# A change to a kernel

A Trainium2 kernel in raw Bass. Each change is traced through the code before it is run; then its result is given, and at the end why.

## The inputs

From the reference program:

~~~python
kernel_name = 'mk_flamingo_gated_d1_seqx_r4_dd8f09'
~~~

The reference program's inputs, by name, type and shape:

~~~text
x: float32 [8, 256, 256]
ctx_1024: float32 [8, 120, 256]
g_xattn: float32 [1]
g_ffn: float32 [1]
L0_xattn_Wq: float32 [256, 16, 16]
L0_xattn_Wk: float32 [256, 4, 16]
L0_xattn_Wv: float32 [256, 4, 16]
L0_xattn_Wo: float32 [16, 256]
L0_ffn_gate_w: float32 [8, 256]
L0_ffn_gate_up_proj: float32 [8, 2048, 256]
L0_ffn_down_proj: float32 [8, 256, 1024]
~~~

## The kernel

This version passes the check below. Parts that the changes do not touch are left out, as marked.

~~~python
from contextlib import ExitStack
import numpy as np
import concourse.bass as bass
from concourse import mybir
F32 = mybir.dt.float32
F32R = mybir.dt.float32r
BF16 = mybir.dt.bfloat16
I32 = mybir.dt.int32
U32 = mybir.dt.uint32
ALU = mybir.AluOpType
ACT = mybir.ActivationFunctionType
AX = mybir.AxisListType
P = 128
B, S, D = 8, 256, 256
A = 120
KVH, GROUPS, HD = 4, 4, 16
E, I = 8, 1024
T = B * S
NT = T // P
TB = S // P
KC = D // P
HR = 2 * HD
EPS = 1e-5
LEAD = 2
NBLK = (2 * T + LEAD * P + E * (P - 1)) // P
NCOL = NBLK + 5
FULL = 2 * T // P
PAIRS = (FULL - LEAD) // 2
HALF = I // 2
JH = HALF // P
GU = KC * 2 * I
DN = (I // P) * D
RING = 4
CODES = 8 * (E - 2) + 7
PIECE = GU // 2
PIECES_GU = GU // PIECE
CHUNK = 512
assert DN == PIECE
CAP = T + P
SLOTS = E * CAP // P
BEGINS = SLOTS + 2
META = E
XW = D + E + 2
RSTD, SHIFT = E, E + 1
KEEP = 16
SETS = ((0, 1), (2, 3), (4, 5), (6,), (7,))
KEYS = ((0, 1), (1, 4), (4, 8))
SET_OF = {b: g for g, s in enumerate(SETS) for b in s}
ENDS = {s[-1]: g for g, s in enumerate(SETS)}
NS = len(SETS)
LEAD_SET = 1
assert E * (P - 1) + LEAD * P < CAP and FULL % 2 == 0 and LEAD == 2
PAIR = KVH // 2
RANK_AT = KVH * A
QUAD = P // KVH
assert HD + E <= QUAD and A < P
INV_AT = D + E
PICKS = 2 * TB
DEPTH = 4
WOG_AT = 160
CONSTS = {}
# ... lines 62 to 70 left out
NCONST = _const_columns()
NKV = 2 * KC * P + KC * KVH * HD + KC * E + 2
NWQ = KC * GROUPS * P
def build_program(nc, x_d, xT_d, ctx_d, kvw_d, wq_d, wo_d, woT_d, gu_d, dn_d, const_d, out_d):
    rows_d = nc.dram_tensor("rows_scratch", (T + P, XW), F32, kind="Internal").ap()
    ctx = ExitStack()
    with ctx:
        def sb(name, shape, dt=F32):
            return ctx.enter_context(nc.sbuf_tensor(name, shape, dt))
        def sem(name):
            return ctx.enter_context(nc.semaphore(name))
# ... lines 82 to 91 left out
        ones = sb("ones", [P, P])
# ... lines 93 to 127 left out
        chosen = sb("chosen", [P, NT + 1, E], BF16)
        before_bf = sb("before_bf", [P, P], BF16)
        hole_bf = sb("hole_bf", [P, 1, E], BF16)
        hole = sb("hole", [P, 1])
        token_lead = sb("token_lead", [P, LEAD], I32)
        lead_expert = sb("lead_expert", [P, 1], I32)
        first_silu = sb("first_silu", [P, 1])
        ones_bf = sb("ones_bf", [P, P], BF16)
        base_bf = sb("base_bf", [P, 1, E], BF16)
        slot_i = sb("slot_i", [P, 2, NT, 2], I32)
        slot_f = sb("slot_f", [P, 2, NT, 2])
        slot, place = slot_f[:, 0, :, :], slot_f[:, 1, :, :]
        value = sb("value", [P, NT, 2])
# ... lines 141 to 176 left out
        late = xT_all[:, :, :].rearrange("p k n -> p (k n)")
# ... lines 178 to 195 left out
        misc = ctx.enter_context(nc.psum_tensor("misc", [P, 512], F32))
        qbank = ctx.enter_context(nc.psum_tensor("qbank", [P, 512], F32))
        sc = ctx.enter_context(nc.psum_tensor("sc", [P, TB, 512], F32))
        pT = ctx.enter_context(nc.psum_tensor("pT", [P, TB, 512], F32))
        att = ctx.enter_context(nc.psum_tensor("att", [P, TB, 512], F32))
        bank = [misc[:, :], qbank[:, :]] + [sc[:, i, :] for i in range(TB)] + [pT[:, i, :] for i in range(TB)] + [att[:, i, :] for i in range(TB)]
        o_ps, rden_ps = misc[:, 0:S], misc[:, S:2 * S]
        def score_ps(j, hh):
            at = (PAIR * j + hh % PAIR) * A
            return sc[:, hh // PAIR, at:at + A]
        inv_ps = att[:, 0, INV_AT:INV_AT + BEGINS]
        tab_ps = att[0:1, 1, D:D + 5 * NCOL]
        assert D + 5 * NCOL <= 512 - 3 * E
        count_ps = sc[:, 1, RANK_AT:RANK_AT + E]
        lead_inv_ps = qbank[:, 0:BEGINS]
        last_inv_ps = att[:, 1, 0:BEGINS]
        rank_ps = sc[:, 0, RANK_AT:RANK_AT + 4 * E].rearrange("p (t e) -> p t e", e=E)
        last_rank_ps = att[:, 1, 512 - 3 * E:512].rearrange("p (t e) -> p t e", e=E)
        def c(name, n=P):
            a, b = CONSTS[name]
            return const[0:n, a:b]
        ident = c("ident")
        const_in, masks_in, wkv_in, wq_in, wo_in, woT_in = (
            sem(n) for n in ("const_in", "masks_in", "wkv_in", "wq_in", "wo_in", "woT_in"))
# ... lines 220 to 234 left out
        chosen_ready, rank_psum, slot_ready, value_ready, gap_ready, odds_ready, row_ready = (
            sem(n) for n in ("chosen_ready", "rank_psum", "slot_ready", "value_ready", "gap_ready", "odds_ready",
                             "row_ready"))
        hits_ready, last_hits, upto_ready, inverted, token_at_ready, rows_out, rows_filler, out_init, zero_out = (
            sem(n) for n in ("hits_ready", "last_hits", "upto_ready", "inverted", "token_at_ready", "rows_out", "rows_filler",
                             "out_init", "zero_out"))
        rows_tabled, tab_psum, tables_ready, all_landed = (
            sem(n) for n in ("rows_tabled", "tab_psum", "tables_ready", "all_landed"))
# ... lines 243 to 246 left out
        w_hi, w_lo, w_lo_first = sem("w_hi"), sem("w_lo"), sem("w_lo_first")
        x_loaded = [sem(f"x_loaded{p}") for p in range(2)]
# ... lines 249 to 251 left out
        x_staged, xT_made, xT_hi, xT_split = (sem(n) for n in ("x_staged", "xT_made", "xT_hi", "xT_split"))
# ... lines 253 to 255 left out
        def x_bank(s):
            return bank[4 + s] if isinstance(s, int) and s < LEAD else bank[7]
        def gu_part(where, part, col, n):
            flat = gu[:, :, :, :].rearrange("p s q n -> p (s q n)")
            return flat[:, bass.ds(where * (2 * GU) + (part * GU + col), n)]
        def dn_part(where, part, col, n):
            flat = dn[:, :, :, :].rearrange("p s q n -> p (s q n)")
            return flat[:, bass.ds(where * (2 * DN) + (part * DN + col), n)]
        def piece_of(where, part, p):
            return gu_part(where, part, p * PIECE, PIECE) if p < 2 else dn_part(where, part, 0, DN)
        def chunk_of(part, p, n):
            if p < 2:
                return gu[:, 0, part, p * PIECE + n * CHUNK:p * PIECE + (n + 1) * CHUNK]
            return dn[:, 0, part, n * CHUNK:(n + 1) * CHUNK]
        def rank_bank(g):
            return last_rank_ps if g == NS - 1 else rank_ps
        def tiles_of(g):
            return TB * SETS[g][0], TB * (SETS[g][-1] + 1)
        x_v = x_d[0:T, :].rearrange("(t p) d -> p t d", p=P)
        SPAN = 2 * S
        EARLY_CONST = CONSTS["before"][0]
        def load_xT(eng, g):
            eng.dma_start(xT_all[:, :, SPAN * g:SPAN * (g + 1)], xT_d[:, :, SPAN * g:SPAN * (g + 1)])\
               .then_inc(xT_in[g], 16)
        def load_x(eng, b):
            eng.dma_start(x[:, TB * b:TB * b + TB, :], x_v[:, TB * b:TB * b + TB, :]).then_inc(x_in[b], 16)
        @block.sync
        def _(sp):
            sp.dma_start(kvw[:, :], kvw_d).then_inc(wkv_in, 16)
            sp.dma_start(heads[:, :], wq_d).then_inc(wq_in, 16)
            load_xT(sp, 0)
            load_x(sp, 0)
            load_x(sp, 1)
            load_xT(sp, 1)
            def load_piece(q):
                e, p = divmod(q, 3)
                if e >= 1:
                    sp.wait_ge(w_lo, q - 2)
                src = gu_d[e][:, p * PIECE:(p + 1) * PIECE] if p < 2 else dn_d[e]
                sp.dma_start(wraw[:, p * PIECE:(p + 1) * PIECE], src).then_inc(w_in[p], 16)
            load_x(sp, 2)
            load_x(sp, 3)
            sp.dma_start(const[:, EARLY_CONST:NCONST], const_d[:, EARLY_CONST:NCONST]).then_inc(masks_in, 16)
            load_piece(0)
            load_xT(sp, 2)
# ... lines 301 to 306 left out
            load_x(sp, 7)
            sp.dma_start(out_d[0:P, :], x_d[T:T + P, 0:D]).then_inc(zero_out, 16)
            sp.dma_start(rows_d[0:P, :], x_d[T:T + P, :]).then_inc(rows_filler, 16)
            out_v = out_d[P:P + T, :].rearrange("(t p) d -> p t d", p=P)
            rows_v = rows_d[P:P + T, :].rearrange("(t p) d -> p t d", p=P)
            def store_rows(g):
                a, z = TB * SETS[g][0], TB * (SETS[g][-1] + 1)
                sp.wait_ge(row_ready, g + 1)
                sp.wait_ge(rstd2_ready, z if g < NS - 2 else 2 * B)
                sp.dma_start(rows_v[:, a:z, :], x[:, a:z, :]).then_inc(lead_rows_out if g <= LEAD_SET else rows_out, 16)
            for b in range(B):
                if b - 2 in ENDS:
                    store_rows(ENDS[b - 2])
                sp.wait_ge(x2_ready, b + 1)
                sp.dma_start(out_v[:, TB * b:TB * b + TB, :], x[:, TB * b:TB * b + TB, 0:D]).then_inc(out_init, 16)
                if 3 <= b <= 4:
                    load_piece(b)
            store_rows(NS - 2)
            store_rows(NS - 1)
            for q in range(5, 3 * E):
                load_piece(q)
            sp.wait_ge(out_init, 16 * B)
            sp.wait_ge(zero_out, 16)
            sp.wait_ge(all_landed, 1)
            sp.wait_ge(loads_ended, 1)
        @block.gpsimd
        def _(pool):
            nc.gpsimd.memset(ones[:, :], 1.0).then_inc(fills, 1)
            nc.gpsimd.memset(ones_bf[:, :], 1.0).then_inc(fills, 1)
            nc.gpsimd.memset(expo[:, :], -0.5).then_inc(fills, 1)
# ... lines 337 to 344 left out
            def split_low(e, p):
                pool.wait_ge(w_hi, 3 * e + (p + 1))
                where = e & 1
                nc.gpsimd.tensor_tensor(piece_of(where, 1, p), wraw[:, p * PIECE:(p + 1) * PIECE],
                                        piece_of(where, 0, p), ALU.subtract).then_inc(w_lo, 1)
            def split_low_first(p, a=0, z=PIECE // CHUNK):
                pool.wait_ge(w_hi, p + 1)
                for n in range(a, z):
                    nc.gpsimd.tensor_tensor(chunk_of(1, p, n), wraw[:, p * PIECE + n * CHUNK:p * PIECE + (n + 1) * CHUNK],
                                            chunk_of(0, p, n), ALU.subtract).then_inc(w_lo_first, 1)
            n_step = [0]
            def power(var, b, n, out, sig):
# ... lines 357 to 361 left out
            def score_scale(b, n):
                pool.wait_ge(moments1, TB * (b + n))
                power(mv, b, n, rs[:, TB * b:TB * (b + n)], rs_ready)
            def second_norm(g):
                a, n = SETS[g][0], len(SETS[g])
                pool.wait_ge(moments2, TB * (a + n))
                rstd = x[:, TB * a:TB * (a + n), D + RSTD]
                power(mv2, a, n, rstd, rstd2_ready)
                pool.wait_ge(rstd2_ready, 2 * a + n)
                tmp = mean_rstd[:, g % 2, 0:TB * n]
                n_step[0] += 1
                nc.gpsimd.tensor_tensor(tmp, mv2[:, TB * a:TB * (a + n), 0], rstd, ALU.mult).then_inc(pool_step, 1)
                pool.wait_ge(pool_step, n_step[0])
                nc.gpsimd.tensor_scalar(x[:, TB * a:TB * (a + n), D + SHIFT], tmp, -1.0, None, ALU.mult)\
                  .then_inc(rstd2_ready, n)
            def last_rstds():
                a, n = SETS[NS - 2][0], 2
                pool.wait_ge(moments2, TB * (a + n))
                pool.wait_ge(rstd2_ready, 2 * a)
                power(mv2, a, n, x[:, TB * a:TB * (a + n), D + RSTD], rstd2_ready)
            def share_out(g):
                a, z = tiles_of(g)
                n = z - a
                pool.wait_ge(chosen_ready, g + 1)
                pool.wait_ge(odds_ready, g + 1)
                if g >= 1:
                    pool.wait_ge(row_ready, g)
                n_step[0] += 1
                nc.gpsimd.tensor_tensor(wpart[:, 0:n, :, :], pick[:, a:z, :, :],
                                        odds[:, a:z, :].rearrange("p t (k o) -> p t k o", o=1).broadcast_to([P, n, 2, E]),
                                        ALU.mult).then_inc(pool_step, 1)
                pool.wait_ge(pool_step, n_step[0])
                nc.gpsimd.tensor_tensor(x[:, a:z, D:D + E], wpart[:, 0:n, 0, :], wpart[:, 0:n, 1, :], ALU.add)\
                  .then_inc(row_ready, 1)
            def place_values(g):
                a, z = tiles_of(g)
                pool.wait_ge(slot_ready, g + 1)
                nc.gpsimd.tensor_tensor(
                    value[:, a:z, :], c("token")[:, a:z].rearrange("p (t o) -> p t o", o=1).broadcast_to([P, z - a, 2]),
                    place[:, a:z, :], ALU.subtract).then_inc(value_ready, 1)
                pool.wait_ge(value_ready, g + 1)
            def mark_places(b):
                if b >= DEPTH:
                    pool.wait_ge(inverted, b - DEPTH + 1)
                for i in range(PICKS):
                    t, k = TB * b + i // 2, i % 2
                    ins = nc.gpsimd.tensor_scalar(at_place[b % DEPTH][:, i, :], c("place"), place[:, t, k:k + 1],
                                                  value[:, t, k:k + 1], ALU.is_equal, ALU.mult)
                ins.then_inc(hits_ready, 1)
            def column(s):
                return pool.value_load(tab[0:1, 4, bass.ds(s, 1)], min_val=0, max_val=SLOTS - 1)
            def keep_index(into, s, i):
                nc.gpsimd.tensor_copy(into[:, i:i + 1], token_at[:, bass.ds(column(s), 1)]).then_inc(index_kept, 1)
            def gather(s, q, index, ready=T):
                if not isinstance(s, int) or s >= 2:
# ... lines 417 to 419 left out
                nc.gpsimd.indirect_dma_start(out=xg[:, q, :], out_offset=None, in_=rows_d[0:P + ready, :],
                                             in_offset=bass.IndirectOffsetOnAxis(ap=index, axis=0)).then_inc(x_loaded[q], 16)
            def gather_lead():
                pool.wait_ge(lead_ready, 1)
                pool.wait_ge(rows_filler, 16)
                pool.wait_ge(lead_rows_out, 16 * (LEAD_SET + 1))
                for s in range(LEAD):
                    gather(s, s % 2, token_lead[:, s:s + 1], ready=S * (SETS[LEAD_SET][-1] + 1))
            score_scale(0, 1)
            score_scale(1, 1)
            score_scale(2, 2)
            pool.wait_ge(masks_in, 16)
            split_low_first(0)
            for t in range(1, B + 1):
                if t in (2, 4):
                    score_scale(t + 2, 2)
                if t == B:
                    place_values(NS - 2)
                    last_rstds()
                    share_out(NS - 2)
                elif t == B - 1:
                    place_values(NS - 3)
                    for b in SETS[NS - 3]:
                        mark_places(b)
                    share_out(NS - 3)
                elif t - 2 in ENDS:
                    place_values(ENDS[t - 2])
                    for b in SETS[ENDS[t - 2]]:
                        mark_places(b)
                    share_out(ENDS[t - 2])
                    if ENDS[t - 2] == LEAD_SET:
                        split_low_first(2, 0, 2)
                        gather_lead()
                        split_low_first(2, 2, 4)
                        pool.wait_ge(w_lo_first, 3 * (PIECE // CHUNK))
                        pool.sem_inc(w_lo, 1)
                if t - 1 in ENDS and t < B - 1:
                    second_norm(ENDS[t - 1])
                if t == 1:
                    split_low_first(1)
                if t == 4:
                    pool.wait_ge(w_lo_first, 2 * (PIECE // CHUNK))
                    pool.sem_inc(w_lo, 2)
            share_out(NS - 1)
# ... lines 464 to 469 left out
            def middle_piece(s):
                v = pool.value_load(tab[0:1, 1, bass.ds(s, 1)], min_val=0, max_val=CODES)
                with pool.If(v > 0):
                    split_low((v >> 3) + 1, 1)
            def end_pieces(s):
                v = pool.value_load(tab[0:1, 2, bass.ds(s, 1)], min_val=0, max_val=CODES)
                with pool.If(v > 0):
                    for p in range(3):
                        with pool.If((v & (1 << p)) > 0):
                            split_low((v >> 3) + 1, p)
            def step(s, r, lead=False):
                if not lead:
                    middle_piece(s)
                pool.wait_ge(index_kept, s * 2 + 3)
                here, ahead = (r + 1) % RING, (r + 2) % RING
                scatter(s - 1, r, index_out[:, r:r + 1])
                gather(s + 4, here % 2, index_in[:, here:here + 1])
                keep_index(index_out, s, here)
                keep_index(index_in, s + 5, ahead)
                if lead:
                    split_low(1, 1)
                    split_low(1, 2)
                else:
                    end_pieces(s)
                pool.wait_ge(y_added, 16 * s)
                pool.sem_inc(y_free, 1)
# ... lines 496 to 498 left out
            pool.wait_ge(index_kept, 2)
            pool.wait_ge(rows_out, 16 * (NS - 1 - LEAD_SET))
            gather(LEAD, LEAD % 2, index_in[:, LEAD:LEAD + 1])
            pool.wait_ge(tables_ready, 1)
# ... lines 503 to 514 left out
            SURE = (FULL - 1) // RING
# ... lines 516 to 526 left out
            ROUNDS = (NBLK - 1) // RING
# ... lines 528 to 538 left out
        def _(act):
            def load_ctx(g):
                a, z = KEYS[g][0] * A, KEYS[g][1] * A
                act.dma_start(ctxT[:, :, a:z], ctx_d[:, :, a:z]).then_inc(ctx_in[g], 16)
# ... lines 543 to 550 left out
            def split_high(e, p):
                act.wait_ge(w_in[p], (e + 1) * 16)
                where = e & 1
                nc.scalar.activation(piece_of(where, 0, p), wraw[:, p * PIECE:(p + 1) * PIECE],
                                     ACT.Copy).then_inc(w_hi, 1)
# ... lines 556 to 572 left out
            def copy_shares(b):
                act.wait_ge(rden_psum, b + 1)
                if b >= 1:
                    act.wait_ge(oT_ready, b)
                nc.scalar.activation(rdenT[:, :], rden_ps, ACT.Copy).then_inc(rden_copied, 1)
            def copy_v(n, b0, b1, src):
                act.wait_ge(v_psum, n)
                act.wait_ge(fills, 4)
                nc.scalar.activation(v[:, b0:b1, :, 0:HD].rearrange("a b h d -> a (b h) d"),
                                     src.rearrange("a (n d) -> a n d", d=HD), ACT.Copy).then_inc(v_ready, 1)
# ... lines 583 to 590 left out
            def second_odds(g):
                act.wait_ge(gap_ready, g + 1)
                act.wait_ge(rstd2_ready, 2 * SETS[g][0] + len(SETS[g]) if g < NS - 2 else 2 * SETS[NS - 2][0] + 2)
                for t in range(TB * SETS[g][0], TB * (SETS[g][-1] + 1)):
                    ins = nc.scalar.activation(odds[:, t, :], gaps[:, t, :], ACT.Exp, scale=x[:, t, D + RSTD:D + RSTD + 1])
                ins.then_inc(odds_ready, 1)
            def stage(s, q):
                act.wait_ge(x_loaded[q], 16 * ((s >> 1) + 1))
                nc.scalar.activation(xs[:, :], xg[:, q, 0:D], ACT.Identity, scale=xg[:, q, D + RSTD:D + RSTD + 1],
                                     bias=xg[:, q, D + SHIFT:D + SHIFT + 1]).then_inc(x_staged, 1)
                nc.scalar.activation(meta[:, bass.ds((s & (KEEP - 1)) * META, META)], xg[:, q, D:D + META], ACT.Copy)\
                  .then_inc(weights_kept, 1)
            def x_high(s, par):
                act.wait_ge(xT_made, s + 1)
                nc.scalar.activation(xT[:, par, 0, :, :].rearrange("p c t -> p (c t)"), x_bank(s)[:, 0:D],
                                     ACT.Copy).then_inc(xT_hi, 1)
# ... lines 607 to 632 left out
            def gate(s, hf):
                act.wait_ge(gu_made, 2 * s + hf + 1)
                if not isinstance(s, int) or s >= 1:
                    act.wait_ge(h_made, 2 * s + hf - 1)
                nc.scalar.activation(silu[:, hf, :], bank[2 * hf][:, :], ACT.Silu).then_inc(silu_made, 1)
            def h_high(s, hf):
                act.wait_ge(hT_made, 2 * s + hf + 1)
                nc.scalar.activation(hT[:, hf, 0, :], bank[4 + hf][:, :], ACT.Copy).then_inc(hT_hi, 1)
            def middle_piece(s):
                v = act.value_load(tab[0:1, 1, bass.ds(s, 1)], min_val=0, max_val=CODES)
                with act.If(v > 0):
                    split_high((v >> 3) + 1, 1)
            def end_pieces(s):
                v = act.value_load(tab[0:1, 2, bass.ds(s, 1)], min_val=0, max_val=CODES)
                with act.If(v > 0):
                    if not isinstance(s, int) or s >= 1:
                        act.wait_ge(y_made, s)
                    for p in range(3):
                        with act.If((v & (1 << p)) > 0):
                            split_high((v >> 3) + 1, p)
            def step(s, par):
                gate(s, 0)
                h_high(s - 1, 1)
                x_high(s + 1, 1 - par)
                stage(s + 2, par)
                middle_piece(s)
                gate(s, 1)
                h_high(s, 0)
                end_pieces(s)
            nc.scalar.activation(first_silu[:, :], ones[:, 0:1], ACT.Silu)
            gate(0, 0)
            gate(0, 1)
            h_high(0, 0)
            second_odds(NS - 2)
            second_odds(NS - 1)
            gate(1, 0)
            h_high(0, 1)
            split_high(1, 0)
            gate(1, 1)
            stage(2, 0)
            x_high(2, 0)
            h_high(1, 0)
            split_high(1, 1)
            stage(3, 1)
            split_high(1, 2)
            act.wait_ge(tables_ready, 1)
            with act.Fori(0, PAIRS) as i:
                step(i * 2 + LEAD, 0)
# ... lines 681 to 691 left out
            h_high(last, 1)
            act.wait_ge(x_loaded[0], 16 * ((last + 6) >> 1))
            act.wait_ge(x_loaded[1], 16 * ((last + 5) >> 1))
            act.sem_inc(loads_ended, 1)
        @block.tensor
        def _(pe):
# ... lines 698 to 714 left out
            def warm_up(n):
                for _ in range(n):
                    nc.tensor.matmul(qbank[:, 0:P], ones[:, :], ones[:, :], start=True, stop=True)
# ... lines 718 to 771 left out
            def ranks(g):
                a, z = TB * SETS[g][0], TB * (SETS[g][-1] + 1)
                n = z - a
                wide = n + (z == NT)
                if g >= 1:
                    pe.wait_ge(slot_ready, g)
                if g == LEAD_SET + 1:
                    pe.wait_ge(hole_ready, 1)
                pe.wait_ge(exp_done, TB * min(SETS[g][-1] + 3, B))
                if g == NS - 1:
                    pe.wait_ge(x2_ready, B)
                out = rank_bank(g)[:, 0:wide, :].rearrange("p t e -> p (t e)")
                if g == LEAD_SET:
                    pe.wait_ge(chosen_ready, g + 1)
                    for t in range(z):
                        nc.tensor.matmul(count_ps, ones_bf[:, :], chosen[:, t, :], start=(t == 0), stop=(t == z - 1))
                nc.tensor.matmul(out, ones_bf[:, :], base_bf[:, :, :].broadcast_to([P, wide, E]), start=True, stop=False)
                if g > LEAD_SET:
                    nc.tensor.matmul(out, ones_bf[:, :], hole_bf[:, :, :].broadcast_to([P, wide, E]), start=False, stop=False)
                for t in range(a):
                    nc.tensor.matmul(out, ones_bf[:, :], chosen[:, t:t + 1, :].broadcast_to([P, wide, E]),
                                     start=False, stop=False)
                pe.wait_ge(chosen_ready, g + 1)
                for t in range(a, z):
                    later = a + wide - (t + 1)
                    if later:
                        nc.tensor.matmul(rank_bank(g)[:, t + 1 - a:wide, :].rearrange("p t e -> p (t e)"), ones_bf[:, :],
                                         chosen[:, t:t + 1, :].broadcast_to([P, later, E]), start=False, stop=False)
                nc.tensor.matmul(out, before_bf[:, :], chosen[:, a:a + wide, :].rearrange("p t e -> p (t e)"),
                                 start=False, stop=True).then_inc(rank_psum, 1)
            def invert(b, first, last, to):
                if b >= B - 2:
                    pe.wait_ge(last_hits, b - (B - 3))
                else:
                    pe.wait_ge(hits_ready, b + 1)
                pe.wait_ge(upto_ready, b + 1)
                for i in range(PICKS):
                    mm = nc.tensor.matmul(to, at_place[b % DEPTH][:, i, :], upto[:, b % DEPTH, i, :],
                                          start=(b == first and i == 0), stop=(b == last and i == PICKS - 1))
                mm.then_inc(inverted, 1)
# ... lines 812 to 835 left out
            def transpose_x(s):
                pe.wait_ge(x_staged, s + 1)
                if not isinstance(s, int) or s >= 1:
                    pe.wait_ge(xT_split, s)
                for k in range(KC):
                    mm = nc.tensor.transpose(x_bank(s)[:, k * P:(k + 1) * P], xs[:, k * P:(k + 1) * P], ident)
                mm.then_inc(xT_made, 1)
# ... lines 843 to 878 left out
            def expand(s, par, hf, e, between=None):
                if hf == 0:
                    pe.wait_ge(xT_hi, s + 1)
                    pe.wait_ge(w_lo, PIECES_GU if isinstance(s, int) and s < LEAD else (e + 1) * 3)
                if not isinstance(s, int) or s >= 1:
                    pe.wait_ge(h_made, 2 * s + hf - 1)
                where = e & 1
                for k in range(KC):
                    if k == 1 and between is not None:
                        between()
                    for xp, wp in ((0, 0), (0, 1), (1, 0)):
                        if hf == 0 and k == 0 and xp == 1:
                            pe.wait_ge(xT_split, s + 1)
                        for n, col in ((0, hf * HALF), (1, I + hf * HALF)):
                            mm = nc.tensor.matmul(bank[2 * hf + n][:, :], xT[:, par, xp, k, :],
                                                  gu_part(where, wp, k * 2 * I + col, HALF),
                                                  start=(k == 0 and xp == 0 and wp == 0), stop=(k == KC - 1 and xp == 1))
                mm.then_inc(gu_made, 1)
            def transpose_h(s, hf):
                pe.wait_ge(h_made, 2 * s + hf + 1)
                if not isinstance(s, int) or s >= 1:
                    pe.wait_ge(hT_split, 2 * s + hf - 1)
                for j in range(JH):
                    mm = nc.tensor.transpose(bank[4 + hf][:, j * P:(j + 1) * P], h[:, hf, j * P:(j + 1) * P], ident)
                mm.then_inc(hT_made, 1)
            def contract(s, hf, e):
                pe.wait_ge(hT_split, 2 * s + hf + 1)
                if isinstance(s, int) and s == 0 and hf == 0:
                    pe.wait_ge(w_lo, 3)
                if hf == 0 and (not isinstance(s, int) or s >= 1):
                    pe.wait_ge(y_out, s)
                where = e & 1
                for j in range(JH):
                    for hp, wp in ((0, 0), (0, 1), (1, 0)):
                        mm = nc.tensor.matmul(bank[6][:, 0:D], hT[:, hf, hp, j * P:(j + 1) * P],
                                              dn_part(where, wp, (hf * JH + j) * D, D),
                                              start=(hf == 0 and j == 0 and hp == 0 and wp == 0),
                                              stop=(hf == 1 and j == JH - 1 and hp == 1))
                if hf == 1:
                    mm.then_inc(y_made, 1)
            def expert_of(s):
                return pe.value_load(tab[0:1, 0, bass.ds(s, 1)], min_val=0, max_val=E - 1)
            def step(s, par):
                e = expert_of(s)
                expand(s, par, 0, e)
                e_before = expert_of(s - 1)
                transpose_h(s - 1, 1)
                contract(s - 1, 0, e_before)
                transpose_x(s + 1)
                expand(s, par, 1, e)
                transpose_h(s, 0)
                contract(s - 1, 1, e_before)
            def ranks_and_second_rows():
                ranks(NS - 2)
                transpose_x(1)
            def last_ranks():
                ranks(NS - 1)
            def turn_tables():
                pe.wait_ge(rows_tabled, 1)
                for k in range(5):
                    mm = nc.tensor.matmul(tab_ps[:, k * NCOL:(k + 1) * NCOL], tab_rows[:, k:k + 1], ident[:, 0:NCOL],
                                          start=True, stop=True)
                mm.then_inc(tab_psum, 1)
            late = SETS[NS - 3][0]
            pe.wait_ge(lead_expert_set, 1)
            e = pe.value_load(lead_expert[0:1, 0:1], min_val=0, max_val=E - 1)
            expand(0, 0, 0, e, between=ranks_and_second_rows)
            pe.wait_ge(slot_ready, NS - 1)
            expand(0, 0, 1, e, between=last_ranks)
            transpose_h(0, 0)
            expand(1, 1, 0, e)
            transpose_h(0, 1)
            pe.wait_ge(ends_read, 1)
            for b in SETS[NS - 3]:
                invert(b, late, B - 1, last_inv_ps)
            contract(0, 0, e)
            invert(B - 2, late, B - 1, last_inv_ps)
            invert(B - 1, late, B - 1, last_inv_ps)
            expand(1, 1, 1, e)
            transpose_h(1, 0)
            contract(0, 1, e)
            turn_tables()
            transpose_x(2)
            pe.wait_ge(tables_ready, 1)
# ... lines 963 to 980 left out
        def _(dve):
            V = nc.vector
            n_step = [0]
            def link(ins):
                n_step[0] += 1
                ins.then_inc(dve_step, 1)
                dve.wait_ge(dve_step, n_step[0])
            def moments(b, of, into, sig):
# ... lines 989 to 994 left out
            def first_moments(b):
                dve.wait_ge(x_in[b], 16)
                moments(b, stats, mv, moments1)
# ... lines 998 to 1026 left out
            def normalise_o(b):
                dve.wait_ge(o_psum, b + 1)
                if b >= 1:
                    dve.wait_ge(att_psum, b)
                V.tensor_tensor(oT[:, :], o_ps, rdenT[:, :], ALU.mult).then_inc(oT_ready, 1)
# ... lines 1032 to 1040 left out
            def best_two(b):
                dve.wait_ge(att_psum, b + 1)
                for j in range(TB):
                    V.max(top[:, TB * b + j, :], att[:, j, D:D + E]).then_inc(dve_step, 1)
                    n_step[0] += 1
                dve.wait_ge(dve_step, n_step[0])
                V.tensor_tensor(ties[:, TB * b:TB * (b + 1), :, :],
                                att[:, :, D:D + E].rearrange("p j (k e) -> p j k e", k=1).broadcast_to([P, TB, 2, E]),
                                top[:, TB * b:TB * (b + 1), 0:2].rearrange("p j (k e) -> p j k e", e=1)
                                .broadcast_to([P, TB, 2, E]), ALU.is_equal).then_inc(top_done, 1)
            def choose(g):
                a, z = tiles_of(g)
                dve.wait_ge(top_done, SETS[g][-1] + 1)
                n = z - a
                both = ties[:, a:z, :, :]
                link(V.tensor_tensor(both, both, c("prio").rearrange("p (o q e) -> p o q e", o=1, q=1)
                                     .broadcast_to([P, n, 2, E]), ALU.mult))
                def first_of(k):
                    link(V.tensor_reduce(best[:, 0:n, 0], ties[:, a:z, k, :], AX.X, ALU.max))
                    link(V.tensor_tensor(pick[:, a:z, k, :], ties[:, a:z, k, :], best[:, 0:n, :].broadcast_to([P, n, E]),
                                         ALU.is_equal))
                first_of(0)
                link(V.scalar_tensor_tensor(out=ties[:, a:z, 1, :], in0=pick[:, a:z, 0, :], scalar=-2.0 * E,
                                            in1=ties[:, a:z, 1, :], op0=ALU.mult, op1=ALU.add))
                first_of(1)
                V.tensor_tensor(chosen[:, a:z, :], pick[:, a:z, 0, :], pick[:, a:z, 1, :], ALU.add)\
                 .then_inc(chosen_ready, 1)
            def add_residual(b):
                rows = x[:, TB * b:TB * b + TB, 0:D]
                V.tensor_tensor(rows, att[:, :, 0:D], rows, ALU.add).then_inc(x2_ready, 1)
            def second_moments(b):
                dve.wait_ge(x2_ready, b + 1)
                moments(b, stats2, mv2, moments2)
            def logit_gap(g):
                a, z = tiles_of(g)
                V.tensor_tensor(gaps[:, a:z, :], top[:, a:z, 0:2], top[:, a:z, 0:1].broadcast_to([P, z - a, 2]),
                                ALU.subtract).then_inc(gap_ready, 1)
            def ranks_of_picks(g):
                a, z = tiles_of(g)
                n = z - a
                dve.wait_ge(rank_psum, g + 1)
                link(V.tensor_tensor(prod[:, 0:n, :, :], pick[:, a:z, :, :],
                                     rank_bank(g)[:, 0:n, :].rearrange("p t (o e) -> p t o e", o=1).broadcast_to([P, n, 2, E]),
                                     ALU.mult))
            def leave_hole():
                link(V.tensor_scalar(hole[0:1, :], count_ps[0:1, 0:1], -1.0, float(LEAD * P), ALU.mult, ALU.add))
                V.tensor_scalar(hole_bf[0:1, 0, 0:1], hole[0:1, :], 0.0, None, ALU.max).then_inc(hole_ready, 1)
            def slots(g):
                a, z = tiles_of(g)
                n = z - a
                whole = lambda ap, i: ap[:, i, a:z, :].rearrange("p t k -> p (t k)")
                with nc.allow_low_precision(reason="whole numbers below 2 ** 24"):
                    link(V.tensor_reduce(whole(slot_i, 0), prod[:, 0:n, :, :].rearrange("p t k e -> p (t k) e"),
                                         AX.X, ALU.add))
                link(V.tensor_scalar(whole(slot_i, 1), whole(slot_i, 0), P - 1, None, ALU.bitwise_and))
                V.tensor_copy(slot_f[:, :, a:z, :], slot_i[:, :, a:z, :]).then_inc(slot_ready, 1)
            def mark_slots(b):
                dve.wait_ge(slot_ready, SET_OF[b] + 1)
                if b >= DEPTH:
                    dve.wait_ge(inverted, b - DEPTH + 1)
                V.tensor_tensor(upto[:, b % DEPTH, :, :],
                                c("begin").rearrange("p (o n) -> p o n", o=1).broadcast_to([P, PICKS, BEGINS]),
                                slot[:, TB * b:TB * (b + 1), :].rearrange("p t (k o) -> p (t k) o", o=1)
                                .broadcast_to([P, PICKS, BEGINS]), ALU.is_le).then_inc(upto_ready, 1)
            def value_of_last():
                a, z = tiles_of(NS - 1)
                dve.wait_ge(slot_ready, NS)
                link(V.tensor_tensor(
                    value[:, a:z, :], c("token")[:, a:z].rearrange("p (t o) -> p t o", o=1).broadcast_to([P, z - a, 2]),
                    place[:, a:z, :], ALU.subtract))
            def mark_places(b):
                dve.wait_ge(inverted, b - DEPTH + 1)
                for i in range(PICKS):
                    t, k = TB * b + i // 2, i % 2
                    ins = V.tensor_scalar(at_place[b % DEPTH][:, i, :], c("place"), place[:, t, k:k + 1],
                                          value[:, t, k:k + 1], ALU.is_equal, ALU.mult)
                ins.then_inc(last_hits, 1)
            def last_shifts():
                a, n = SETS[NS - 2][0], 2
                rows = slice(TB * a, TB * (a + n))
                dve.wait_ge(rstd2_ready, 2 * a + n)
                V.scalar_tensor_tensor(out=x[:, rows, D + SHIFT], in0=mv2[:, rows, 0], scalar=-1.0,
                                       in1=x[:, rows, D + RSTD], op0=ALU.mult, op1=ALU.mult).then_inc(rstd2_ready, n)
            def add_places(g):
                dve.wait_ge(inverted, SETS[g][-1] + 1)
                if g == 0:
                    link(V.tensor_copy(from_begin, inv_ps))
                else:
                    inverse = lead_inv_ps if g == LEAD_SET else last_inv_ps
                    link(V.tensor_tensor(from_begin, inverse, from_begin, ALU.add))
            def find_tokens():
                add_places(NS - 1)
                V.scalar_tensor_tensor(out=token_at[:, :], in0=from_begin[:, 0:SLOTS], scalar=c("filler"),
                                       in1=from_begin[:, 1:SLOTS + 1], op0=ALU.add, op1=ALU.subtract).then_inc(token_at_ready, 1)
            def x_low(s, par):
                dve.wait_ge(xT_hi, s + 1)
                V.tensor_tensor(xT[:, par, 1, :, :].rearrange("p c t -> p (c t)"), x_bank(s)[:, 0:D],
                                xT[:, par, 0, :, :].rearrange("p c t -> p (c t)"), ALU.subtract).then_inc(xT_split, 1)
            def product(s, hf):
                dve.wait_ge(silu_made, 2 * s + hf + 1)
                if not isinstance(s, int) or s >= 1:
                    dve.wait_ge(hT_made, 2 * s + hf - 1)
                V.tensor_tensor(h[:, hf, :], silu[:, hf, :], bank[2 * hf + 1][:, :], ALU.mult).then_inc(h_made, 1)
            def h_low(s, hf):
                dve.wait_ge(hT_hi, 2 * s + hf + 1)
                V.tensor_tensor(hT[:, hf, 1, :], bank[4 + hf][:, :], hT[:, hf, 0, :], ALU.subtract)\
                 .then_inc(hT_split, 1)
            def weigh(s, last=False):
                e = dve.value_load(tab[0:1, 0, bass.ds(s, 1)], min_val=0, max_val=E - 1)
                dve.wait_ge(weights_kept, s + 1)
                kept = meta[:, bass.ds((s & (KEEP - 1)) * META, E)]
                V.tensor_reduce(den[:, :], kept, AX.X, ALU.add).then_inc(den_made, 1)
                dve.wait_ge(den_made, s * 2 + 1)
                V.reciprocal(den[:, :], den[:, :]).then_inc(den_made, 1)
                dve.wait_ge(den_made, s * 2 + 2)
                scale = weight[:, s & 1:(s & 1) + 1] if isinstance(s, int) else weight[:, bass.ds(s & 1, 1)]
                V.tensor_scalar(scale, meta[:, bass.ds((s & (KEEP - 1)) * META + e, 1)], den[:, 0:1], tg[:, 1:2],
                                ALU.mult, ALU.mult).then_inc(weight_made, 1)
                dve.wait_ge(weight_made, s + 1)
                dve.wait_ge(y_made, s + 1)
                if last:
                    dve.wait_ge(y_free, s + RING)
                else:
                    dve.wait_ge(y_free, s + 1)
                out = y[:, 0, :] if last else y[:, :, :].rearrange("p r d -> p (r d)")[:, bass.ds((s & (RING - 1)) * D, D)]
                V.tensor_scalar(out, bank[6][:, 0:D], scale, None, ALU.mult).then_inc(y_out, 1)
# ... lines 1167 to 1227 left out
                    link(V.tensor_copy(before_bf[:, :], c("before")))
# ... lines 1229 to 1255 left out
                        if t + 3 < B:
                            first_moments(t + 3)
            x_low(0, 0)
            best_two(B - 1)
            logit_gap(NS - 1)
            add_residual(B - 1)
            ranks_of_picks(NS - 2)
            slots(NS - 2)
            x_low(1, 1)
            choose(NS - 1)
            product(0, 0)
            second_moments(B - 2)
            second_moments(B - 1)
            ranks_of_picks(NS - 1)
            V.tensor_copy(ends_f[:, :], last_rank_ps[:, TB, :]).then_inc(ends_read, 1)
            slots(NS - 1)
            value_of_last()
            product(0, 1)
            h_low(0, 0)
            dve.wait_ge(value_ready, NS - 1)
            mark_places(B - 2)
            mark_slots(B - 2)
            last_shifts()
            mark_places(B - 1)
            mark_slots(B - 1)
            dve.wait_ge(ends_read, 1)
            cmp_ = count_area.rearrange("p (e n) -> p e n", e=E)
            link(V.tensor_tensor(cmp_, ends_f[:, :].rearrange("p (e o) -> p e o", o=1).broadcast_to([P, E, NT]),
                                 c("limits").rearrange("p (e n) -> p e n", e=E), ALU.is_gt))
            link(V.tensor_reduce(nblk[:, :], cmp_, AX.X, ALU.add))
            cum = count_area[:, 0:E * E].rearrange("p (e n) -> p e n", e=E)
            link(V.tensor_tensor(cum, c("upto_it").rearrange("p (e n) -> p e n", e=E),
                                 nblk[:, :].rearrange("p (o e) -> p o e", o=1).broadcast_to([P, E, E]), ALU.mult))
            link(V.tensor_reduce(endblk[:, :], cum, AX.X, ALU.add))
            link(V.tensor_scalar(skip[:, :], nblk[:, :], -1.0, float(CAP // P), ALU.mult, ALU.add))
            find_tokens()
            product(1, 0)
            h_low(0, 1)
            def aside(ins):
                n_step[0] += 1
                ins.then_inc(dve_step, 1)
            aside(V.tensor_scalar(by_row[:, 0, :], endblk[:, :], c("row"), None, ALU.is_le))
            aside(V.scalar_tensor_tensor(out=by_row[:, 1, :], in0=endblk[:, :], scalar=c("row"), in1=skip[:, :],
# ... lines 1299 to 1307 left out
            link(V.tensor_tensor(code_first[:, :], code_first[:, :], c("first"), ALU.add))
# ... lines 1309 to 1313 left out
                                         op0=ALU.add, op1=ALU.mult))
            aside(V.tensor_copy(tab_rows[:, 1:2], row_sum[:, 3:4]))
            aside(V.tensor_scalar(last_block[:, :], endblk[:, E - 1:E], -1.0, None, ALU.add))
            link(V.tensor_tensor(tab_rows[:, 2:3], row_sum[:, 2:3], row_sum[:, 3:4], ALU.add))
            dve.sem_inc(rows_tabled, 1)
            product(1, 1)
            h_low(1, 0)
            dve.wait_ge(tab_psum, 1)
            V.tensor_copy(tab[0:1, :, :], tab_ps.rearrange("o (k s) -> o k s", k=5)).then_inc(tables_ready, 1)
            x_low(2, 0)
            dve.wait_ge(tables_ready, 1)
            weigh(0)
            def step(s, par):
                product(s, 0)
                h_low(s - 1, 1)
                x_low(s + 1, 1 - par)
                product(s, 1)
                h_low(s, 0)
                weigh(s - 1)
# ... lines 1333 to 1349 left out
    def put(name, value):
        a, b = CONSTS[name]
        out[:, a:b] = value
# ... lines 1353 to 1381 left out
def kernel(**inputs):
# ... lines 1383 to 1392 left out
    def by_chunk(a):
        return a.reshape(KC, P, -1).transpose(1, 0, 2).reshape(P, -1)
# ... lines 1395 to 1421 left out
    aps = [nc.dram_tensor(f"in_{k}", a.shape, mybir.dt.from_np(a.dtype), kind="ExternalInput").ap() for k, a in arrays.items()]
    out = nc.dram_tensor("out", (T + P, D), F32, kind="ExternalOutput").ap()
# ... lines 1424 to 1427 left out
~~~

## The check

Each version is built for the chip and then run in the instruction-level simulator with its race detector on. The run must end, and the outputs must be finite and agree with the reference within bounds. A version can fail by a data race, a semaphore race, a deadlock, NaN or inf, wrong values, a read of memory that it has not written, or a refusal by the build. The simulator fills memory that was never written with NaN and refuses most reads of bytes that still belong to an earlier tile. The race detector takes semaphore waits and drains, with what follows from them, as order. Queue order serves between TensorE's matmuls and transposes, except in the row-tile case below; on another engine it does not order a compute instruction's write after an earlier compute instruction's read, whatever the distance. It also counts as data races, when nothing orders them, two engines on one PSUM bank and 32-partition quadrant, reads included; two matmuls from different row tiles of one tiling mode into one bank and quadrant; and two Pool instructions in which different Q7 cores both read or both write the same 16 partitions, the cores being counted from each operand's start partition. A wait on an engine's compute instruction covers its earlier compute instructions. Most reads of SBUF or PSUM bytes last written under another tensor's name are refused, padding included.

## Change 1, to the kernel above

~~~diff
--- before.py
+++ after.py
@@ -131,7 +131,7 @@
         hole = sb("hole", [P, 1])
         token_lead = sb("token_lead", [P, LEAD], I32)
         lead_expert = sb("lead_expert", [P, 1], I32)
-        first_silu = sb("first_silu", [P, 1])
+        first_silu = sb("first_silu", [P, 2])
         ones_bf = sb("ones_bf", [P, P], BF16)
         base_bf = sb("base_bf", [P, 1, E], BF16)
         slot_i = sb("slot_i", [P, 2, NT, 2], I32)
@@ -210,6 +210,7 @@
         lead_inv_ps = qbank[:, 0:BEGINS]
         last_inv_ps = att[:, 1, 0:BEGINS]
         rank_ps = sc[:, 0, RANK_AT:RANK_AT + 4 * E].rearrange("p (t e) -> p t e", e=E)
+        late_rank_ps = pT[:, 0, RANK_AT:RANK_AT + 4 * E].rearrange("p (t e) -> p t e", e=E)
         last_rank_ps = att[:, 1, 512 - 3 * E:512].rearrange("p (t e) -> p t e", e=E)
         def c(name, n=P):
             a, b = CONSTS[name]
@@ -268,7 +269,7 @@
                 return gu[:, 0, part, p * PIECE + n * CHUNK:p * PIECE + (n + 1) * CHUNK]
             return dn[:, 0, part, n * CHUNK:(n + 1) * CHUNK]
         def rank_bank(g):
-            return last_rank_ps if g == NS - 1 else rank_ps
+            return last_rank_ps if g == NS - 1 else late_rank_ps if g == NS - 2 else rank_ps
         def tiles_of(g):
             return TB * SETS[g][0], TB * (SETS[g][-1] + 1)
         x_v = x_d[0:T, :].rearrange("(t p) d -> p t d", p=P)
@@ -317,12 +318,14 @@
             for b in range(B):
                 if b - 2 in ENDS:
                     store_rows(ENDS[b - 2])
+                if b == B - 1:
+                    store_rows(NS - 2)
+                    store_rows(NS - 1)
                 sp.wait_ge(x2_ready, b + 1)
                 sp.dma_start(out_v[:, TB * b:TB * b + TB, :], x[:, TB * b:TB * b + TB, 0:D]).then_inc(out_init, 16)
                 if 3 <= b <= 4:
                     load_piece(b)
-            store_rows(NS - 2)
-            store_rows(NS - 1)
+            sp.wait_ge(x_loaded[0], 32)
             for q in range(5, 3 * E):
                 load_piece(q)
             sp.wait_ge(out_init, 16 * B)
@@ -400,14 +403,15 @@
                     value[:, a:z, :], c("token")[:, a:z].rearrange("p (t o) -> p t o", o=1).broadcast_to([P, z - a, 2]),
                     place[:, a:z, :], ALU.subtract).then_inc(value_ready, 1)
                 pool.wait_ge(value_ready, g + 1)
-            def mark_places(b):
-                if b >= DEPTH:
+            def mark_places(b, first=0, end=PICKS):
+                if b >= DEPTH and first == 0:
                     pool.wait_ge(inverted, b - DEPTH + 1)
-                for i in range(PICKS):
+                for i in range(first, end):
                     t, k = TB * b + i // 2, i % 2
                     ins = nc.gpsimd.tensor_scalar(at_place[b % DEPTH][:, i, :], c("place"), place[:, t, k:k + 1],
                                                   value[:, t, k:k + 1], ALU.is_equal, ALU.mult)
-                ins.then_inc(hits_ready, 1)
+                if end == PICKS:
+                    ins.then_inc(hits_ready, 1)
             def column(s):
                 return pool.value_load(tab[0:1, 4, bass.ds(s, 1)], min_val=0, max_val=SLOTS - 1)
             def keep_index(into, s, i):
@@ -433,26 +437,29 @@
             for t in range(1, B + 1):
                 if t in (2, 4):
                     score_scale(t + 2, 2)
-                if t == B:
-                    place_values(NS - 2)
+                if t == B - 1:
+                    place_values(NS - 3)
+                    mark_places(B - 4)
+                    mark_places(B - 3, 0, PICKS // 2)
                     last_rstds()
+                    mark_places(B - 3, PICKS // 2)
+                    share_out(NS - 3)
                     share_out(NS - 2)
-                elif t == B - 1:
-                    place_values(NS - 3)
-                    for b in SETS[NS - 3]:
-                        mark_places(b)
-                    share_out(NS - 3)
-                elif t - 2 in ENDS:
+                elif t < B and t - 2 in ENDS and ENDS[t - 2] == LEAD_SET:
+                    place_values(LEAD_SET)
+                    mark_places(SETS[LEAD_SET][0])
+                    share_out(LEAD_SET)
+                    mark_places(SETS[LEAD_SET][1])
+                    split_low_first(2, 0, 1)
+                    gather_lead()
+                    split_low_first(2, 1, 4)
+                    pool.wait_ge(w_lo_first, 3 * (PIECE // CHUNK))
+                    pool.sem_inc(w_lo, 1)
+                elif t < B and t - 2 in ENDS:
                     place_values(ENDS[t - 2])
                     for b in SETS[ENDS[t - 2]]:
                         mark_places(b)
                     share_out(ENDS[t - 2])
-                    if ENDS[t - 2] == LEAD_SET:
-                        split_low_first(2, 0, 2)
-                        gather_lead()
-                        split_low_first(2, 2, 4)
-                        pool.wait_ge(w_lo_first, 3 * (PIECE // CHUNK))
-                        pool.sem_inc(w_lo, 1)
                 if t - 1 in ENDS and t < B - 1:
                     second_norm(ENDS[t - 1])
                 if t == 1:
@@ -659,19 +666,20 @@
                 gate(s, 1)
                 h_high(s, 0)
                 end_pieces(s)
-            nc.scalar.activation(first_silu[:, :], ones[:, 0:1], ACT.Silu)
+            nc.scalar.activation(first_silu[:, 0:1], ones[:, 0:1], ACT.Silu)
             gate(0, 0)
             gate(0, 1)
-            h_high(0, 0)
             second_odds(NS - 2)
             second_odds(NS - 1)
+            h_high(0, 0)
+            nc.scalar.activation(first_silu[:, 1:2], ones[:, 0:1], ACT.Silu)
             gate(1, 0)
             h_high(0, 1)
             split_high(1, 0)
             gate(1, 1)
+            h_high(1, 0)
             stage(2, 0)
             x_high(2, 0)
-            h_high(1, 0)
             split_high(1, 1)
             stage(3, 1)
             split_high(1, 2)
@@ -780,6 +788,8 @@
                 pe.wait_ge(exp_done, TB * min(SETS[g][-1] + 3, B))
                 if g == NS - 1:
                     pe.wait_ge(x2_ready, B)
+                if g == NS - 2:
+                    pe.wait_ge(xT_split, 1)
                 out = rank_bank(g)[:, 0:wide, :].rearrange("p t e -> p (t e)")
                 if g == LEAD_SET:
                     pe.wait_ge(chosen_ready, g + 1)
@@ -931,8 +941,6 @@
             def ranks_and_second_rows():
                 ranks(NS - 2)
                 transpose_x(1)
-            def last_ranks():
-                ranks(NS - 1)
             def turn_tables():
                 pe.wait_ge(rows_tabled, 1)
                 for k in range(5):
@@ -943,17 +951,15 @@
             pe.wait_ge(lead_expert_set, 1)
             e = pe.value_load(lead_expert[0:1, 0:1], min_val=0, max_val=E - 1)
             expand(0, 0, 0, e, between=ranks_and_second_rows)
-            pe.wait_ge(slot_ready, NS - 1)
-            expand(0, 0, 1, e, between=last_ranks)
+            expand(0, 0, 1, e)
+            ranks(NS - 1)
             transpose_h(0, 0)
             expand(1, 1, 0, e)
             transpose_h(0, 1)
             pe.wait_ge(ends_read, 1)
-            for b in SETS[NS - 3]:
+            for b in range(late, B):
                 invert(b, late, B - 1, last_inv_ps)
             contract(0, 0, e)
-            invert(B - 2, late, B - 1, last_inv_ps)
-            invert(B - 1, late, B - 1, last_inv_ps)
             expand(1, 1, 1, e)
             transpose_h(1, 0)
             contract(0, 1, e)
@@ -1103,7 +1109,7 @@
                                 slot[:, TB * b:TB * (b + 1), :].rearrange("p t (k o) -> p (t k) o", o=1)
                                 .broadcast_to([P, PICKS, BEGINS]), ALU.is_le).then_inc(upto_ready, 1)
             def value_of_last():
-                a, z = tiles_of(NS - 1)
+                a, z = tiles_of(NS - 2)[0], NT
                 dve.wait_ge(slot_ready, NS)
                 link(V.tensor_tensor(
                     value[:, a:z, :], c("token")[:, a:z].rearrange("p (t o) -> p t o", o=1).broadcast_to([P, z - a, 2]),
@@ -1259,25 +1265,26 @@
             best_two(B - 1)
             logit_gap(NS - 1)
             add_residual(B - 1)
+            second_moments(B - 2)
+            second_moments(B - 1)
+            choose(NS - 1)
             ranks_of_picks(NS - 2)
             slots(NS - 2)
             x_low(1, 1)
-            choose(NS - 1)
             product(0, 0)
-            second_moments(B - 2)
-            second_moments(B - 1)
             ranks_of_picks(NS - 1)
             V.tensor_copy(ends_f[:, :], last_rank_ps[:, TB, :]).then_inc(ends_read, 1)
             slots(NS - 1)
             value_of_last()
+            last_shifts()
+            mark_places(B - 2)
+            mark_slots(B - 2)
             product(0, 1)
             h_low(0, 0)
-            dve.wait_ge(value_ready, NS - 1)
-            mark_places(B - 2)
-            mark_slots(B - 2)
-            last_shifts()
             mark_places(B - 1)
             mark_slots(B - 1)
+            product(1, 0)
+            find_tokens()
             dve.wait_ge(ends_read, 1)
             cmp_ = count_area.rearrange("p (e n) -> p e n", e=E)
             link(V.tensor_tensor(cmp_, ends_f[:, :].rearrange("p (e o) -> p e o", o=1).broadcast_to([P, E, NT]),
@@ -1288,8 +1295,6 @@
                                  nblk[:, :].rearrange("p (o e) -> p o e", o=1).broadcast_to([P, E, E]), ALU.mult))
             link(V.tensor_reduce(endblk[:, :], cum, AX.X, ALU.add))
             link(V.tensor_scalar(skip[:, :], nblk[:, :], -1.0, float(CAP // P), ALU.mult, ALU.add))
-            find_tokens()
-            product(1, 0)
             h_low(0, 1)
             def aside(ins):
                 n_step[0] += 1
@@ -1317,10 +1322,10 @@
             link(V.tensor_tensor(tab_rows[:, 2:3], row_sum[:, 2:3], row_sum[:, 3:4], ALU.add))
             dve.sem_inc(rows_tabled, 1)
             product(1, 1)
-            h_low(1, 0)
             dve.wait_ge(tab_psum, 1)
             V.tensor_copy(tab[0:1, :, :], tab_ps.rearrange("o (k s) -> o k s", k=5)).then_inc(tables_ready, 1)
             x_low(2, 0)
+            h_low(1, 0)
             dve.wait_ge(tables_ready, 1)
             weigh(0)
             def step(s, par):
~~~

### Trace

1. Hunks in order.
- `first_silu` becomes [P, 2].
- `late_rank_ps` is new: pT bank 0, columns 480:512. `rank_bank(3)` moves there from sc bank 0.
- SP: `store_rows(3)` and `store_rows(4)` move before the b=7 output store; new wait `x_loaded[0]` 32 before pieces 5 and up.
- Pool: `mark_places` can run in halves; `place_values(3)` is dropped; `last_rstds` and `share_out(3)` move to t=7; the lead branch is reordered.
- ACT: the odds go before `h_high(0, 0)`; a second dummy Silu; `h_high(1, 0)` goes before `stage(2, 0)`.
- PE: `ranks(3)` waits `xT_split` 1; `ranks(4)` follows `expand(0, 0, 1)`; the wait on `slot_ready` 4 before that expand goes; inverts 4..7 run together.
- DVE: `value_of_last` covers tiles 12:16; moments, `choose(4)`, `last_shifts`, `product(1, 0)` and `find_tokens` move; `h_low(1, 0)` moves from before the `tab` copy to after `x_low(2, 0)`.

2. Dummy Silu: each writes its own column, and `ones` is already read by the first one. It closes.

3. Does `late_rank_ps` meet another user of bank 4? `x_bank(0)` is bank 4; its readers are `x_high(0)` and `x_low(0, 0)`, and `xT_split` 1 covers both, since x_low waits on `xT_hi`. The ranks start with `start=True` and are 2*8 = 16 columns wide. The next writer is `transpose_h(0, 0)`, which waits `h_made` 1 from `product(0, 0)`; DVE issues that after `ranks_of_picks(3)`, and a wait on a compute instruction covers earlier compute instructions of its engine. Closed by `pe.wait_ge(h_made, 2 * s + hf + 1)`.

4. Is dropping `slot_ready` 4 before `expand(0, 0, 1)` safe? It writes banks 2 and 3. `ranks(3)` no longer uses bank 2. Reads for set 2 are covered by `slot_ready` 3 inside `ranks(3)`, the count read by `hole_ready`, the exponentials by `exp_done` 16. `ranks(4)` still waits `slot_ready` 4. Safe.

5. Does SP hang? At b=7 `store_rows(3)` needs `row_ready` 4 and `rstd2_ready` 16; `store_rows(4)` needs `row_ready` 5. `rstd2_ready` reaches 12 by `second_norm(2)` at t=6, 14 by `last_rstds`, 16 by `last_shifts`. `last_rstds` needs `moments2` 16, which DVE gives after `add_residual(7)`, before any rank wait. The odds follow `gate(0, 1)`, which needs only `expand(0, 0, 1)`. Tiles 14:16 of x are covered by `rstd2_ready` 16, as DVE issues `last_shifts` after the residual. `x_loaded[0]` 32 needs `gather(2)`, which waits `rows_out` 48, all three stores being earlier on SP. Pieces 3 and 4 are loaded at b=3 and b=4, so `split_high(1, 0)` does not need the late loads. No cycle.

6. Pool halves: for b=5 the first half waits `inverted` 2 and only the second increments `hits_ready`, so `invert(5)` sees 6 after all four columns. `value[:, 12:16]` is now written by DVE after `slot_ready` 5, linked, and read only by DVE's `mark_places` 6 and 7. Nothing waits for `value_ready` 4 any more. Sound.

7. Inverts: `invert(7)` needs `last_hits` 2, and DVE gets there through `product(0, 1)` (`silu_made` 2) and `h_low(0, 0)` (`hT_hi` 1, after the odds), neither of which needs the late inverts. `product(1, 0)` needs `silu_made` 3, from `expand(1, 1, 0)`, which precedes the inverts on PE. `find_tokens` needs `inverted` 8. The chain runs.

8. The moved `h_low(1, 0)`: what did it order? Before the change DVE ran `product(1, 1)`, `h_low(1, 0)`, `dve.wait_ge(tab_psum, 1)`, then the copy of `tab_ps`. `h_low(1, 0)` waits `hT_hi` 3, and ACT issued `h_high(1, 0)` after `x_high(2, 0)`, which waits `xT_made` 3. So the copy came after `transpose_x(2)` and after ACT's read of its result.

9. Which bank is that? `tab_ps = att[0:1, 1, D:D + 5 * NCOL]` is att bank 1, partition 0. `x_bank(2)` gives `bank[7]`, which is `att[:, 1, :]`; the transposes write columns 0:256 on all 128 partitions. Both touch bank 7, quadrant 0. The Trainium skill's PSUM page says a TensorE write and a VectorE read of one bank and quadrant collide even at disjoint columns.

10. What orders them now? ACT runs `h_high(1, 0)` before `stage(2, 0)`, and DVE's `h_low(1, 0)` comes after the copy, so the copy waits only for `tab_psum` 1. PE goes from `turn_tables()` straight to `transpose_x(2)`, which waits `x_staged` 3 and `xT_split` 2. `xT_split` 2 is `x_low(1, 1)`, long done. `x_staged` 3 is `stage(2, 0)`, which waits `x_loaded[0]` 32, from `gather(LEAD, ...)`.

11. Could that gather wait for `tables_ready`, and so follow the copy? Pool's `pool.wait_ge(tables_ready, 1)` stands after it. The lines before `index_kept` 2 and part of `gather` are left out, but the earlier version settles it: there the copy followed `x_high(2, 0)`, hence `stage(2, 0)`, hence this gather. A gather behind `tables_ready` would have deadlocked the version that passes, and nothing in the diff adds such a wait. So no path leads from the copy to `transpose_x(2)`, and none back: `tab_psum` is incremented before the transposes.

12. ACT is in the same position: `x_high(2, 0)` reads bank 7 after `xT_made` 3, with no order against DVE's copy. `x_low(2, 0)` follows the copy on DVE and closes nothing for it.

13. Weighing: no deadlock was found, values and spaces hold, and the one open place is DVE's read of `tab_ps` against PE's `transpose_x(2)` writes (and ACT's read) in bank 7, quadrant 0. Order is missing whatever the timing, and the race detector counts one bank and quadrant as a conflict. The forecast is a data race at the table copy.

Verdict before the run: it fails with a data race (chance of passing: 4 in 100).

### Result

The version failed with a data race.

~~~text
PsumBankConflict: PSUM bank conflict (core 0): DVE READ(att) and the earlier PE WRITE(att) both use PSUM bank 7, partitions 0-31, and nothing orders them: the earlier instruction is PE instruction #428 and engine DVE is only synchronized with PE instructions through #426.
Prior Instruction I-5177 :  PE Matmult out=[dt.float32@att_set+640:[[1024, 128], [1, 128]]] in=[dt.float32@const_set:[[1269, 128], [1, 128]], dt.float32@xT_all_set+788:[[4096, 128], [1, 128]]] start_tensor_calc=True stop_tensor_calc=True is_transpose=True tile_size=(128, 128) tile_position=(0, 0)  update:S[xT_made]++1
Current Instruction I-7837 : DVE TensorCopy wait:S[tab_psum]>=1 out=[dt.int32@tab_set:[[230, 1], [1, 230]]] in=[dt.float32@att_set+768:[[1024, 1], [1, 230]]]  update:S[tables_ready]++1
~~~

## Why change 1 failed

Another version passed the same check. Against the failing version:

~~~diff
--- before.py
+++ after.py
@@ -204,8 +204,8 @@
             at = (PAIR * j + hh % PAIR) * A
             return sc[:, hh // PAIR, at:at + A]
         inv_ps = att[:, 0, INV_AT:INV_AT + BEGINS]
-        tab_ps = att[0:1, 1, D:D + 5 * NCOL]
-        assert D + 5 * NCOL <= 512 - 3 * E
+        tab_ps = att[0:1, 0, D:D + 5 * NCOL]
+        assert D + 5 * NCOL <= 512
         count_ps = sc[:, 1, RANK_AT:RANK_AT + E]
         lead_inv_ps = qbank[:, 0:BEGINS]
         last_inv_ps = att[:, 1, 0:BEGINS]
~~~

The message pairs DVE's copy of `tab_ps` (`att_set+768`, bank 7 column 256) with a PE transpose into `att_set+640` (bank 7 column 128). That transpose increments `xT_made`, so it is likely the second one of `transpose_x(2)`, since `x_bank(2)` is `bank[7]`.

The edit moved `h_low(1, 0)` from before `dve.wait_ge(tab_psum, 1)` to after `x_low(2, 0)`, and moved ACT's `h_high(1, 0)` ahead of `stage(2, 0)`. In the passing kernel `h_low(1, 0)` waited for `hT_hi` 3, which ACT gave after `x_high(2, 0)`, itself behind `xT_made` 3. The copy therefore followed the transposes. Now the copy waits only for `tab_psum` 1, raised by PE before them, and `transpose_x(2)` does not wait for the copy.

The rule comes from the check and the Trainium skill's PSUM page: two engines on one bank and quadrant collide even at disjoint columns.

The repair's `tab_ps = att[0:1, 0, D:D + 5 * NCOL]` uses bank 6. That is a cure: `contract(0, 1, e)` is earlier on PE, and the next `contract` waits `y_out` 1, from `weigh(0)`, after the copy on DVE. Columns 256:486 fit.

If the accesses overlap, a chip raises `PSUM_COLLISION` and may read wrong data (not run).

The trace in hindsight. The forecast was right, by the true cause. Steps 8 to 11 decided it: the order lost with `h_low(1, 0)`, the shared bank 7, and no path between the copy and `transpose_x(2)`. The result settles that pair. Step 12's second pair, ACT's `x_high(2, 0)` against the copy, is not in the message; the passing version lacks it, its table being in bank 6.

Step 5 overstates "before any rank wait": only the waits for sets 3 and 4 (`rank_psum` 4 and 5) follow there; those for sets 0 to 2 come earlier. Its conclusion stands. Its `rstd2_ready` counts 12 and 14 rest on the left-out `power`. Step 11 met left-out Pool lines but argued from the passing version instead of guessing.

To carry over. When a wait-carrying call is moved past a PSUM read, list the orders its semaphore gave to other data, and check every other engine's use of that bank and quadrant, disjoint columns included.
